# A change to a kernel

A Trainium2 kernel in Tile for eight cores. Each change is traced through the code before it is run; then its result is given, and at the end why.

## The inputs

From the reference program:

~~~python
kernel_name = 'mk_vit_tower_cls_d1_tok_img1024_r4_543267'
~~~

The reference program's inputs, by name, type and shape, before any split over the cores:

~~~text
x: bfloat16 [32, 3, 96, 96]
cls_tok: bfloat16 [1, 1, 256]
L0_tok_cls_token: bfloat16 [1, 1, 256]
L0_tok_cls_pos_embedding: bfloat16 [1, 1, 256]
L0_tok_ln1_g: bfloat16 [768]
L0_tok_ln1_b: bfloat16 [768]
L0_tok_W: bfloat16 [768, 256]
L0_tok_bias: bfloat16 [256]
L0_tok_ln2_g: bfloat16 [256]
L0_tok_ln2_b: bfloat16 [256]
L0_attn_W: bfloat16 [768, 256]
L0_attn_b: bfloat16 [768]
L0_ffn_centroids: bfloat16 [8, 256]
L0_ffn_ln_g: bfloat16 [8, 256]
L0_ffn_ln_b: bfloat16 [8, 256]
L0_ffn_w1: bfloat16 [8, 1024, 256]
L0_ffn_b1: bfloat16 [8, 1024]
L0_ffn_w2: bfloat16 [8, 256, 1024]
L0_ffn_b2: bfloat16 [8, 256]
~~~

## The kernel

This version passes the check below.

~~~python
import numpy as np
import ml_dtypes
from concourse import mybir
import concourse.bass as bass
BF = mybir.dt.bfloat16
F32 = mybir.dt.float32
FR = mybir.dt.float32r
F16 = mybir.dt.float16
OP = mybir.AluOpType
ACTF = mybir.ActivationFunctionType
AX = mybir.AxisListType
G8 = [list(range(8))]
CORES = ("core_a", "core_b", "hbm")
EPS = 1e-5
CAP = 48
NB = CAP // 16
T = 38
def input_shard_spec():
    return {
        "x": (CORES, None, None, None),
        "L0_ffn_ln_g": (CORES, None),
        "L0_ffn_ln_b": (CORES, None),
        "L0_ffn_w1": (CORES, None, None),
        "L0_ffn_b1": (CORES, None),
        "L0_ffn_w2": (CORES, None, None),
    }
def _consts():
    pos = np.arange(36)
    hy, wx = pos // 6, pos % 6
    omega = (1.0 / np.float32(10000.0) ** (np.arange(64, dtype=np.float32) / np.float32(63))).astype(np.float32)
    xx = wx[:, None].astype(np.float32) * omega[None]
    yy = hy[:, None].astype(np.float32) * omega[None]
    pe36 = np.concatenate([np.sin(xx), np.cos(xx), np.sin(yy), np.cos(yy)], 1)
    pe = np.zeros((128, 256), np.float32)
    t_of = np.arange(128) % 64
    i_of = np.arange(128) // 64
    valid = t_of < T
    for i in range(2):
        pe[64 * i + 2:64 * i + 38] = pe36
    nd = np.zeros((2, 128), np.float32)
    for b in range(2):
        nd[b] = valid & ((t_of >= 2) | ((b == 0) & (i_of == 0)))
    dup = lambda b, p: t_of[p] < 2 and not (b == 0 and i_of[p] == 0)
    L = np.zeros((3, 128, 128), np.float32)
    for li, (bs, bd) in enumerate(((0, 0), (0, 1), (1, 1))):
        for p in range(128):
            if not valid[p]:
                continue
            if dup(bd, p):
                if t_of[p] == 1 and bs == 0:
                    L[li, 0, p] = 1.0
                continue
            for q in range(128):
                if nd[bs, q] and (bs < bd or q < p):
                    L[li, q, p] = 1.0
    mask = np.zeros((128, T), np.float32)
    maskt = np.zeros((128, T), np.float32)
    delta = np.zeros((128, T), np.float32)
    s_of = np.arange(T)
    for p in range(128):
        t = t_of[p]
        if t < T:
            mask[p] = np.where(s_of > t, -1e30, 0.0)
            maskt[p] = np.where(t > s_of, -1e30, 0.0)
            delta[p, t] = 1.0
    bones = (i_of[:, None] == i_of[None, :]).astype(np.float32)
    ind = np.zeros((128, 384), np.float32)
    patch = (t_of >= 2) & valid
    ind[0, 128:256] = patch
    ind[1, 256:384] = patch
    ind[2, 256:384] = t_of == 0
    ind[3, 256:384] = t_of == 1
    ind[4, 256:384] = t_of == 1
    pe_hi = pe.astype(ml_dtypes.bfloat16).astype(np.float32)
    pe_lo = pe - pe_hi
    row0 = np.zeros((128, 256), np.float32)
    row0[0, 0:128] = 1.0
    row0[0, 128:256] = ~valid
    e256 = np.tile(256.0 * np.arange(8), (128, 1))
    cb = np.concatenate([ind, pe_hi, pe_lo, row0, mask, maskt, delta, bones, L[0], L[1], L[2], nd[0][:, None], nd[1][:, None], e256], 1)
    kmask = np.zeros((128, 4), np.float32)
    for p in range(128):
        kmask[p, (p % 64) // 16] = 1.0
    cf = np.concatenate([kmask, (nd.T - 1.0) * 1e4, np.tile(np.arange(8.0), (128, 1)), np.eye(128)], 1)
    io = np.tile((256 * np.arange(8)[:, None] + np.arange(CAP)[None]).reshape(-1), (128, 1))
    return cb.astype(ml_dtypes.bfloat16), cf.astype(np.float32), io.astype(np.float16)
def kernel(tc, ins, outs):
    nc = tc.nc
    ET = mybir.EngineType
    with tc.sbuf_pool(name="sb", bufs=1) as pool, tc.psum_pool(name="ps", bufs=8) as pp:
        with tc.manual_schedule(engines={ET.PE, ET.DVE, ET.Activation}):
            _body(tc, nc, ins, outs, pool, pp)
def _body(tc, nc, ins, outs, pool, pp):
    ins = {k: v[(slice(None),) * len(v.shape)] for k, v in ins.items()}
    out = outs[0][:, :, :]
    cb_np, cf_np, io_np = _consts()
    cb_d = nc.inline_tensor(cb_np, name="cbf")
    cf_d = nc.inline_tensor(cf_np, name="cf32")
    io_d = nc.inline_tensor(io_np, name="cio")
    V, S, P, PE, Y = nc.vector, nc.scalar, nc.gpsimd, nc.tensor, nc.sync
    R2 = range(2)
    def sb(shape, dt, name):
        return pool.tile(shape, dt, name=name)
    def ps1(shape, dt, name):
        return pp.tile(shape, dt, name=name, tag="g")
    xt = sb([72, 16, 96], BF, "xt")
    xw = sb([72, 6, 16, 16], BF, "xw")
    idb = sb([128, 128], BF, "idb")
    W = sb([128, 2, 3, 256], BF, "W")
    NCB = cb_np.shape[1]
    cb = sb([128, NCB], BF, "cb")
    cf = sb([128, cf_np.shape[1]], F32, "cf")
    io = sb([128, 8 * CAP], F16, "io")
    wq = sb([128, 6, 256], BF, "wq")
    w1 = sb([128, 8, 256], BF, "w1")
    w2 = sb([128, 2, 1024], BF, "w2")
    gb1 = sb([128, 2, 2, 3], BF, "gb1")
    vec = sb([5, 256], BF, "vec")
    b2t = sb([8, 256], BF, "b2t")
    tbias = sb([1, 256], BF, "tbias")
    rows = sb([128, 768], BF, "rows")
    cen = sb([8, 256], BF, "cen")
    fgb = sb([128, 2, 2], BF, "fgb")
    fb1 = sb([128, 8], BF, "fb1")
    zb = sb([128, 512], BF, "zb")
    onesr = sb([128, 128], FR, "onesr")
    xT = sb([128, 6, 4, 64], FR, "xT")
    xsq = sb([128, 6, 4, 64], FR, "xsq")
    gW = sb([128, 6, 258], FR, "gW")
    V.memset(zb[:], 0.0)
    P.memset(idb[:], 0.0)
    P.affine_select(out=idb[:], in_=idb[:], compare_op=OP.not_equal, fill=1.0, base=0, pattern=[[-1, 128]], channel_multiplier=1)
    V.memset(rows[:], 0.0)
    Y.dma_start(out=xt[:], in_=ins["x"].rearrange("b c (h p) w -> (b c h) p w", p=16))
    S.dma_start(out=gb1[:, 0], in_=ins["L0_tok_ln1_g"].rearrange("(a q c) -> q a c", a=2, c=3))
    Y.dma_start(out=W[:], in_=ins["L0_tok_W"].rearrange("(a q c) d -> q a c d", a=2, c=3))
    S.dma_start(out=gb1[:, 1], in_=ins["L0_tok_ln1_b"].rearrange("(a q c) -> q a c", a=2, c=3))
    S.dma_start(out=tbias[:], in_=ins["L0_tok_bias"].unsqueeze(0))
    S.preload_act_table_set("natural_log_exp_and_others")
    Y.dma_start(out=cb[:], in_=cb_d[:, :])
    for j, (nm_, ap) in enumerate((("L0_tok_ln2_g", None), ("L0_tok_ln2_b", None), ("cls_tok", 0), ("L0_tok_cls_token", 0), ("L0_tok_cls_pos_embedding", 0))):
        P.dma_start(out=vec[j:j + 1], in_=ins[nm_].unsqueeze(0) if ap is None else ins[nm_][0])
    Y.dma_start(out=wq[:], in_=ins["L0_attn_W"].rearrange("(n p) c -> p n c", p=128))
    Y.dma_start(out=rows[0:1, 0:768], in_=ins["L0_attn_b"].unsqueeze(0))
    Y.dma_start(out=cf[:], in_=cf_d[:, :])
    Y.dma_start(out=fgb[:, 0, :], in_=ins["L0_ffn_ln_g"][0].rearrange("(n p) -> p n", p=128))
    Y.dma_start(out=fgb[:, 1, :], in_=ins["L0_ffn_ln_b"][0].rearrange("(n p) -> p n", p=128))
    Y.dma_start(out=w1[:], in_=ins["L0_ffn_w1"][0].rearrange("(n p) d -> p n d", p=128))
    Y.dma_start(out=cen[:], in_=ins["L0_ffn_centroids"])
    Y.dma_start(out=w2[:], in_=ins["L0_ffn_w2"][0].rearrange("(n p) f -> p n f", p=128))
    Y.dma_start(out=io[:], in_=io_d[:, :])
    Y.dma_start(out=fb1[:], in_=ins["L0_ffn_b1"][0].rearrange("(n p) -> p n", p=128))
    Y.dma_start(out=b2t[:], in_=ins["L0_ffn_b2"])
    o = 0
    def cut(n):
        nonlocal o
        o += n
        return cb[:, o - n:o]
    ind = cut(384)[0:5]
    peh, pel = cut(256), cut(256)
    e0 = cut(128)
    inv0 = cut(128)
    mask, maskt, delta = cut(T), cut(T), cut(T)
    bones = cut(128)
    Lm = [cut(128) for _ in range(3)]
    ndc = [cut(1), cut(1)]
    e256 = cut(8)
    kmask = cf[:, 0:4]
    ndb = cf[:, 4:6]
    e8 = cf[:, 6:14]
    idf = cf[:, 14:142]
    xTp = xT[:].rearrange("p c b t -> p (c b) t")
    xsp = xsq[:].rearrange("p c b t -> p (c b) t")
    V.memset(xTp[:, :, 0:2].bitcast(F32), 0.0)
    V.memset(xTp[:, :, 38:64].bitcast(F32), 0.0)
    V.memset(xsp[:, :, 0:2].bitcast(F32), 0.0)
    V.memset(xsp[:, :, 38:64].bitcast(F32), 0.0)
    V.memset(onesr[:].bitcast(F32), 1.0)
    V.memset(gW[:, :, 256:258].bitcast(F32), 1.0)
    epst = sb([128, 2], F32, "epst")
    onesb = sb([1, 128], BF, "onesb")
    V.memset(onesb[:], 1.0)
    V.memset(epst[:, 0:1], EPS)
    V.memset(epst[:, 1:2], EPS * EPS)
    Vt = [sb([128, 16, 17], BF, f"Vt{b}") for b in R2]
    pat = sb([128, 16, 17], BF, "pat")
    P.memset(pat[:], 0.0)
    P.memset(pat[0:1, :, 16:17], 1.0)
    for b in R2:
        P.memset(Vt[b][:, :, 16:17], 1.0)
    wi = [0]
    def warm(n, on=None, w=128):
        src = zb[:, 0:w] if on is None else on
        d = ps1([128, src.shape[1]], F32, f"warm{wi[0]}")
        wi[0] += 1
        for _ in range(n):
            PE.matmul(d[:], lhsT=zb[:, 0:128], rhs=src, start=True, stop=True)
    def bits(t):
        return t[:].bitcast(BF).rearrange("p (n two) -> p n two", two=2)[:, :, 1]
    warm(26)
    xps = [ps1([128, 3, 4, 36], F32, f"xps{a}") for a in range(2)]
    xtv = xt[:].rearrange("q p (w z) -> q w p z", w=6)
    V.tensor_copy(xw[:, 0:3], xtv[:, 0:3])
    V.tensor_copy(xw[:, 3:6], xtv[:, 3:6])
    g1f = sb([128, 6], F32, "g1f")
    S.copy(g1f[:], gb1[:, 0].rearrange("p a c -> p (a c)"))
    Wv = W[:].rearrange("p a c d -> p (a c) d")
    b1f = gb1[:, 1].rearrange("p a c -> p (a c)")
    for a in range(2):
        for w in range(6):
            PE.matmul(xps[a][:, :, :, w::6].rearrange("p c b h -> p b c h"), lhsT=xw[:, w, a * 8:a * 8 + 8].rearrange("q p z -> q (p z)"),
                      rhs=idb[0:72, 0:72], start=True, stop=True)
        if a == 0:
            warm(2)
    ccp = ps1([128, 256], F32, "ccp")
    for k in range(6):
        PE.matmul(ccp[:], lhsT=b1f[:, k:k + 1].broadcast_to([128, 128]), rhs=Wv[:, k], start=(k == 0), stop=False)
    PE.matmul(ccp[:], lhsT=onesb[:], rhs=tbias[:], start=False, stop=True)
    def gwv(k):
        V.tensor_scalar(gW[:, k, 0:256], Wv[:, k], g1f[:, k:k + 1], None, OP.mult)
    def gws(k):
        S.activation(gW[:, k, 0:256], Wv[:, k], ACTF.Copy, scale=g1f[:, k:k + 1])
    def xte(k):
        V.tensor_copy(xT[:, 3 * k:3 * k + 3, :, 2:38], xps[k][:])
    def xse(k):
        S.activation(xsq[:, 3 * k:3 * k + 3, :, 2:38], xps[k][:], ACTF.Square)
    gwv(0), gwv(1), gwv(2), xte(0), xte(1)
    gws(3), gws(4), gws(5)
    cbs = sb([128, 256], F32, "cbs")
    xse(0)
    xse(1)
    S.copy(cbs[:], ccp[:])
    def rsq(dst, var, eps=None, scale=1.0, bias=0.0):
        S.activation(dst, var, ACTF.Ln, bias=epst[:, 0:1] if eps is None else eps, scale=scale)
        S.activation(dst, dst, ACTF.Exp, scale=-0.5, bias=bias)
    def each(shape, dt, name):
        return [sb(shape, dt, f"{name}{b}") for b in R2]
    F = [128, 256]
    C1 = [128, 1]
    nm, msq, var, r1, r2, ra = (each(C1, F32, n) for n in ("nm", "msq", "var", "r1", "r2", "ra"))
    epm = each(C1, F32, "epm")
    u, z, wg, h, att, h1 = (each(F, F32, n) for n in ("u", "z", "wg", "h", "att", "hh"))
    st = [[sb([128, 6], F32, f"st{s}{b}") for b in R2] for s in range(3)]
    mv = [[sb([128, 2], F32, f"mv{s}{b}") for b in R2] for s in range(2)]
    xs0 = each(F, BF, "xs0")
    xsT = each([128, 2, 128], BF, "xsT")
    q = each([128, 2, 128], BF, "q")
    k_ = each([128, 2, 128], BF, "k")
    km = each([128, 4, 2, 128], BF, "km")
    WT = sb([128, 2, 768], BF, "WT")
    wps = {}
    def pe_wt(c):
        wps[c] = ps1([128, 768], BF, f"wps{c}")
        for n in range(6):
            PE.transpose(wps[c][:, n * 128:(n + 1) * 128], wq[:, n, c * 128:(c + 1) * 128], idb[:])
    yps, xp, qp, kp, vp = {}, {}, {}, {}, {}
    qps = {}
    def xTb(t, k, b):
        return t[:, k, 2 * b:2 * b + 2].rearrange("p i t -> p (i t)")
    def pe_y(b):
        yps[b] = ps1([128, 258], F32, f"yps{b}")
        for k in range(6):
            PE.matmul(yps[b][:], lhsT=xTb(xT, k, b), rhs=gW[:, k], start=(k == 0), stop=(k == 5))
    def pe_q(b):
        qps[b] = ps1([128, 128], F32, f"qps{b}")
        for k in range(6):
            PE.matmul(qps[b][:], lhsT=xTb(xsq, k, b), rhs=onesr[:], start=(k == 0), stop=(k == 5))
    csp = ps1([128, 256], F32, "csp")
    csb = sb([128, 256], F32, "csb")
    yps[0] = ps1([128, 258], F32, "yps0")
    for k in range(3):
        PE.matmul(yps[0][:], lhsT=xTb(xT, k, 0), rhs=gW[:, k], start=(k == 0), stop=False)
    for j, k in enumerate((0, 3, 1, 4, 2, 5)):
        PE.matmul(csp[:], lhsT=onesr[:], rhs=gW[:, k, 0:256], start=(j == 0), stop=(j == 5))
    S.activation(csb[:], csp[:], ACTF.Copy, scale=-1.0 / 768)
    for k in range(3, 6):
        PE.matmul(yps[0][:], lhsT=xTb(xT, k, 0), rhs=gW[:, k], start=False, stop=(k == 5))
    pe_q(0)
    gbp = ps1([128, 2, 256], F32, "gbp")
    PE.matmul(gbp[:, 0], lhsT=ind[:, 128:256], rhs=vec[:], start=True, stop=True)
    PE.matmul(gbp[:, 1], lhsT=ind[:, 256:384], rhs=vec[:], start=True, stop=False)
    PE.matmul(gbp[:, 1], lhsT=idb[:], rhs=peh, start=False, stop=False)
    PE.matmul(gbp[:, 1], lhsT=idb[:], rhs=pel, start=False, stop=True)
    pe_y(1)
    pe_q(1)
    pe_wt(0)
    pe_wt(1)
    drep = sb([128, T, 8], BF, "drep")
    P.tensor_copy(drep[:], delta.unsqueeze(2).broadcast_to([128, T, 8]))
    fgf = sb([128, 2], F32, "fgf")
    P.tensor_copy(fgf[:], fgb[:, 0])
    fb1f = sb([128, 8], F32, "fb1f")
    cenm = sb([8, 1], F32, "cenm")
    cens = sb([8, 256], F32, "cens")
    cenc = sb([8, 256], F32, "cenc")
    w1u = sb([128, 2, 1024], BF, "w1u")
    w1T = sb([128, 2, 1024], BF, "w1T")
    w2T = sb([128, 8, 256], BF, "w2T")
    wp1, wp2 = {}, {}
    def pe_w1(c):
        wp1[c] = ps1([128, 1024], BF, f"w1p{c}")
        for n in range(8):
            PE.transpose(wp1[c][:, n * 128:(n + 1) * 128], w1[:, n, c * 128:(c + 1) * 128], idb[:])
    def pe_w2(hh):
        wp2[hh] = ps1([128, 4, 256], BF, f"w2p{hh}")
        for n in range(4):
            for c in range(2):
                PE.transpose(wp2[hh][:, n, c * 128:(c + 1) * 128], w2[:, c, (hh * 4 + n) * 128:(hh * 4 + n + 1) * 128], idb[:])
    def s_msq(b):
        S.activation(msq[b][:], yps[b][:, 256:257], ACTF.Square, scale=1.0 / 768)
    def v_nm(b):
        V.tensor_copy(nm[b][:], yps[b][:, 256:257])
    def v_var(b):
        V.tensor_scalar(epm[b][:], msq[b][:], -1.0, EPS, OP.mult, OP.add)
        V.scalar_tensor_tensor(var[b][:], qps[b][:, 0:1], 1.0 / 768, msq[b][:], OP.mult, OP.max)
    def v_u(b):
        V.scalar_tensor_tensor(u[b][:], csb[:], nm[b][:], yps[b][:, 0:256], OP.mult, OP.add)
    def r_ln1(b):
        rsq(r1[b][:], var[b][:], eps=epm[b][:])
    def v_z(b):
        V.scalar_tensor_tensor(z[b][:], u[b][:], r1[b][:], cbs[:], OP.mult, OP.add)
    def v_bs(s, b, t):
        V.bn_stats(st[s][b][:], t)
    def v_ba(s, b):
        V.bn_aggr(mv[s][b][:], st[s][b][:])
    def v_w(b):
        V.scalar_tensor_tensor(wg[b][:], z[b][:], mv[0][b][:, 0:1], GB[:, 0], OP.subtract, OP.mult)
    def v_h(b):
        V.scalar_tensor_tensor(h[b][:], wg[b][:], r2[b][:], GB[:, 1], OP.mult, OP.add)
    def v_xs0(b):
        V.tensor_scalar(xs0[b][:], h[b][:], mv[1][b][:, 0:1], ra[b][:], OP.subtract, OP.mult)
    def pe_xp(b):
        xp[b] = ps1([128, 2, 128], BF, f"xp{b}")
        for c in range(2):
            PE.transpose(xp[b][:, c], xs0[b][:, c * 128:(c + 1) * 128], idb[:])
    def ev_w1(eng, c, lo, hi):
        (V.tensor_copy if eng is V else S.copy)(w1u[:, c, lo:hi], wp1[c][:, lo:hi])
    def sc_w1(c):
        P.tensor_scalar(w1T[:, c], w1u[:, c], fgf[:, c:c + 1], None, OP.mult)
    GB = sb([128, 2, 256], F32, "GB")
    pe_w1(0)
    pe_w1(1)
    s_msq(0)
    v_nm(0)
    v_var(0)
    r_ln1(0)
    v_u(0)
    S.copy(GB[:], gbp[:])
    v_z(0)
    v_bs(0, 0, z[0][:])
    s_msq(1)
    v_nm(1)
    v_ba(0, 0)
    rsq(r2[0][:], mv[0][0][:, 1:2])
    v_w(0)
    warm(4, bits(wg[0]))
    v_var(1)
    r_ln1(1)
    v_u(1)
    v_h(0)
    S.copy(WT[:, 0], wps[0][:])
    v_z(1)
    warm(4, bits(z[1]))
    v_bs(1, 0, h[0][:])
    warm(4, bits(h[0]))
    v_bs(0, 1, z[1][:])
    v_ba(1, 0)
    rsq(ra[0][:], mv[1][0][:, 1:2])
    v_ba(0, 1)
    rsq(r2[1][:], mv[0][1][:, 1:2])
    v_w(1)
    warm(4, bits(wg[1]))
    v_xs0(0)
    pe_xp(0)
    S.copy(WT[:, 1], wps[1][:])
    v_h(1)
    S.copy(xsT[0][:], xp[0][:])
    v_bs(1, 1, h[1][:])
    v_ba(1, 1)
    rsq(ra[1][:], mv[1][1][:, 1:2])
    v_xs0(1)
    def pe_qk(b):
        kp[b] = ps1([128, 2, 128], F32, f"kp{b}")
        qp[b] = ps1([128, 2, 128], F32, f"qp{b}")
        for n in (2, 3, 0, 1):
            dst = (qp if n < 2 else kp)[b][:, n % 2]
            PE.matmul(dst, lhsT=rows[:, n * 128:(n + 1) * 128], rhs=e0, start=True, stop=False)
            for c in range(2):
                PE.matmul(dst, lhsT=WT[:, c, n * 128:(n + 1) * 128], rhs=xsT[b][:, c], start=False, stop=(c == 1))
    def pe_v(b):
        vp[b] = ps1([128, 256], F32, f"vp{b}")
        PE.matmul(vp[b][:], lhsT=e0, rhs=rows[:, 512:768], start=True, stop=False)
        for c in range(2):
            PE.matmul(vp[b][:], lhsT=xsT[b][:, c], rhs=WT[:, c, 512:768], start=False, stop=(c == 1))
    def s_Vt(b):
        S.copy(Vt[b][:, :, 0:16], vp[b][:].rearrange("p (h d) -> p h d", d=16))
    def v_km(b, v):
        V.tensor_scalar(km[b][:, v], k_[b][:], kmask[:, v:v + 1], None, OP.mult)
    def s_km(b):
        S.activation(km[b][:, 0], k_[b][:], ACTF.Copy, scale=kmask[:, 0:1])
    mrep = mask.unsqueeze(1).broadcast_to([128, 8, T])
    mtrep = maskt.unsqueeze(1).broadcast_to([128, 8, T])
    sps, stp, negm, Dm, PT = {}, {}, {}, {}, {}
    def pe_M(tab, b, r):
        t = tab[b, r] = ps1([128, 304], F32, f"{'s' if tab is sps else 't'}ps{b}{r}")
        PE.matmul(t[:], lhsT=idb[:], rhs=mrep if tab is sps else mtrep, start=True, stop=False, skip_group_check=True)
    def pe_S(b, r):
        rs = slice(64 * r, 64 * r + 64)
        t = sps[b, r]
        for hf in range(2):
            for i in range(2):
                os_ = slice(64 * i, 64 * i + 64)
                PE.matmul(t[os_, hf * 152:hf * 152 + 152], lhsT=q[b][rs, hf, os_], rhs=km[b][rs, :, hf, 64 * i:64 * i + T],
                          start=False, stop=(hf == 1), skip_group_check=True)
    def v_max(b, r):
        negm[b, r] = sb([128, 8], BF, f"negm{b}{r}")
        V.tensor_reduce(negm[b, r][:], sps[b, r][:].rearrange("p (a s) -> p a s", s=T), AX.X, OP.max, negate=True)
    def v_D(b, r):
        Dm[b, r] = sb([128, T, 8], BF, f"D{b}{r}")
        V.tensor_tensor(Dm[b, r][:], drep[:], negm[b, r][:].unsqueeze(1).broadcast_to([128, T, 8]), OP.mult)
    def pe_ST(b, r):
        rs = slice(64 * r, 64 * r + 64)
        t = stp[b, r]
        for hf in range(2):
            for i in range(2):
                os_ = slice(64 * i, 64 * i + 64)
                for v in range(4):
                    PE.matmul(t[os_, hf * 152 + v * T:hf * 152 + (v + 1) * T], lhsT=km[b][rs, v, hf, os_], rhs=q[b][rs, hf, 64 * i:64 * i + T],
                              start=False, stop=False, skip_group_check=True)
    def pe_D(b, r):
        t = stp[b, r]
        PE.matmul(t[:], lhsT=bones, rhs=Dm[b, r][:].rearrange("p t a -> p a t"), start=False, stop=True, skip_group_check=True)
    def s_exp(b, r):
        t = stp[b, r]
        PT[b, r] = sb([128, 8, T], BF, f"PT{b}{r}")
        S.activation(PT[b, r][:].rearrange("p a t -> p (a t)"), t[:], ACTF.Exp, scale=0.25)
    ops = {}
    def pe_AV(b, rr=(0, 1)):
        if -1 in rr:
            ops[b] = ps1([128, 272], F32, f"op{b}")
            PE.matmul(ops[b][:], lhsT=inv0, rhs=pat[:].rearrange("p h d -> p (h d)"), start=True, stop=False, skip_group_check=True)
        op = ops[b]
        for r in rr:
            for i in range(2 if r >= 0 else 0):
                ks = slice(64 * i, 64 * i + T)
                for rem in range(8):
                    hf, v = divmod(rem, 4)
                    hd = hf * 8 + r * 4 + v
                    PE.matmul(op[ks, hd * 17:hd * 17 + 17], lhsT=PT[b, r][ks, rem], rhs=Vt[b][ks, hd], start=False, stop=True, skip_group_check=True)
    rc = each([128, 16], F32, "rc")
    def v_att(b, j):
        oi = ops[b][:].rearrange("p (h d) -> p h d", d=17)
        if j == 0:
            V.reciprocal(rc[b][:], oi[:, :, 16])
        elif j == 1:
            V.tensor_tensor(att[b][:].rearrange("p (h d) -> p h d", d=16), oi[:, :, 0:16], rc[b][:].unsqueeze(2).broadcast_to([128, 16, 16]), OP.mult)
        else:
            (P if b == 0 else V).tensor_tensor(h1[b][:], h[b][:], att[b][:], OP.add)
    cT = sb([128, 2, 8], F32, "cT")
    def pe_cent():
        for c in range(2):
            PE.transpose(cTp[:, c], cenc[:, c * 128:(c + 1) * 128], idf[0:8, 0:8])
    pe_qk(0)
    S.copy(k_[0][:], kp[0][:])
    S.copy(q[0][:], qp[0][:])
    pe_M(sps, 0, 0), pe_M(sps, 0, 1)
    pe_xp(1)
    for v in (1, 2):
        v_km(0, v)
    V.tensor_copy(xsT[1][:], xp[1][:])
    v_km(0, 3)
    s_km(0)
    pe_v(0)
    s_Vt(0)
    pe_M(sps, 1, 0), pe_M(sps, 1, 1)
    pe_S(0, 0)
    pe_S(0, 1)
    ev_w1(S, 0, 0, 1024)
    sc_w1(0)
    v_max(0, 0)
    v_max(0, 1)
    pe_qk(1)
    S.copy(k_[1][:], kp[1][:])
    S.copy(q[1][:], qp[1][:])
    s_km(1)
    for v in (1, 2, 3):
        v_km(1, v)
    v_D(0, 0)
    v_D(0, 1)
    pe_M(stp, 0, 0), pe_M(stp, 0, 1)
    pe_ST(0, 0)
    pe_ST(0, 1)
    pe_v(1)
    s_Vt(1)
    S.activation(cens[:], cen[:], ACTF.Copy, scale=-1.0 / 256, accum_out=cenm[:])
    P.tensor_scalar(cenc[:], cen[:], cenm[:], None, OP.add)
    pe_S(1, 0)
    pe_S(1, 1)
    pe_D(0, 0)
    s_exp(0, 0)
    pe_D(0, 1)
    s_exp(0, 1)
    v_max(1, 0)
    v_max(1, 1)
    v_D(1, 0)
    v_D(1, 1)
    pe_M(stp, 1, 0), pe_M(stp, 1, 1)
    pe_ST(1, 0)
    pe_ST(1, 1)
    pe_AV(0, (-1,))
    pe_D(1, 0)
    s_exp(1, 0)
    pe_D(1, 1)
    s_exp(1, 1)
    pe_AV(0, (0, 1))
    v_att(0, 0)
    v_att(0, 1)
    pe_AV(1, (-1, 0))
    pe_AV(1, (1,))
    v_att(0, 2)
    v_att(1, 0)
    v_att(1, 1)
    cTp = ps1([128, 2, 8], F32, "cTp")
    pe_cent()
    V.tensor_copy(cT[:], cTp[:])
    S.activation(w1T[:, 1], wp1[1][:], ACTF.Copy, scale=fgf[:, 1:2])
    ev_w1(S, 1, 0, 1024)
    warm(3, w=512)
    mx8 = sb([128, 2, 8], F32, "mx8")
    mx = mx8[:, :, 0]
    ix8 = sb([128, 2, 8], mybir.dt.uint32, "ix8")
    lv = sb([128, 2, 2], F32, "lv")
    s2 = sb([128, 2], F32, "s2")
    slot = sb([128, 2], F32, "slot")
    hT = each([128, 2, 128], F32, "hT")
    ge = each([128, 8], F32, "ge")
    t1 = each([128, 8], F32, "tt")
    m2 = each(C1, F32, "mm")
    ns2 = each(C1, F32, "ns2")
    oh = each([128, 8], BF, "oh")
    Pm = each([128, 8 * CAP], BF, "Pm")
    xn = each(F, BF, "xn")
    base = each(F, F32, "base")
    hp, rawp, posp = {}, {}, {}
    def pe_hT(b):
        hp[b] = ps1([128, 2, 128], F32, f"hp{b}")
        for c in range(2):
            PE.transpose(hp[b][:, c], h1[b][:, c * 128:(c + 1) * 128], idf)
        S.copy(hT[b][:], hp[b][:])
    def pe_raw(b):
        rawp[b] = ps1([128, 8], F32, f"rawp{b}")
        for c in range(2):
            PE.matmul(rawp[b][:], lhsT=hT[b][:, c], rhs=cT[:, c], start=(c == 0), stop=(c == 1))
    def v_bn3(b):
        V.bn_stats(st[2][b][:], h1[b][:])
    def v_lv(b):
        V.bn_aggr(lv[:, b], st[2][b][:])
    def v_oh(b, j):
        if j == 0:
            V.max(mx8[:, b], rawp[b][:])
        elif j == 1:
            V.max_index(ix8[:, b], mx8[:, b], rawp[b][:])
        else:
            V.tensor_tensor(oh[b][:], e8, ix8[:, b, 0:1].broadcast_to([128, 8]), OP.is_equal)
    def pe_pos(b):
        posp[b] = ps1([128, 8], F32, f"posp{b}")
        PE.matmul(posp[b][:], lhsT=idb[:], rhs=e256, start=True, stop=False)
        if b == 1:
            PE.matmul(posp[b][:], lhsT=Lm[1], rhs=oh[0][:], start=False, stop=False)
        PE.matmul(posp[b][:], lhsT=Lm[2 * b], rhs=oh[b][:], start=False, stop=True)
    def v_slot(b, j):
        if j == 0:
            V.tensor_tensor_reduce(out=t1[b][:], in0=oh[b][:], in1=posp[b][:], scale=1.0, scalar=0.0, op0=OP.mult, op1=OP.add, accum_out=slot[:, b:b + 1])
        else:
            V.tensor_scalar(Pm[b][:], io[:], slot[:, b:b + 1], None, OP.is_equal)
    def pe_b1():
        b1p = ps1([128, 8], F32, "b1p")
        for f in range(8):
            for c in range(2):
                PE.matmul(b1p[:, f:f + 1], lhsT=w1u[:, c, f * 128:(f + 1) * 128], rhs=fgb[:, 1, c:c + 1], start=(c == 0), stop=(c == 1))
        return b1p
    def s_rs2():
        S.activation(s2[:], lv[:, :, 1], ACTF.Ln, bias=epst[:, 1:2], scale=1.0 + EPS)
        for b in R2:
            S.activation(s2[:, b:b + 1], s2[:, b:b + 1], ACTF.Exp, scale=-0.5, bias=ndb[:, b:b + 1])
    def v_ns2(b):
        V.scalar_tensor_tensor(ns2[b][:], lv[:, b, 0:1], -1.0, s2[:, b:b + 1], OP.mult, OP.mult)
    def s_xn(b):
        S.activation(xn[b][:], h1[b][:], ACTF.Identity, scale=s2[:, b:b + 1], bias=ns2[b][:])
    dp = {}
    pe_hT(0)
    v_att(1, 2)
    v_bn3(1)
    v_bn3(0)
    v_lv(1)
    v_lv(0)
    pe_hT(1)
    warm(1, w=512)
    pe_raw(0)
    pe_raw(1)
    s_rs2()
    v_oh(0, 0)
    v_oh(0, 1)
    v_ns2(0)
    v_oh(1, 0)
    v_ns2(1)
    v_oh(1, 1)
    v_oh(0, 2)
    v_oh(1, 2)
    warm(1, w=256)
    pe_pos(0)
    pe_pos(1)
    s_xn(0)
    s_xn(1)
    v_slot(0, 0)
    v_slot(1, 0)
    v_slot(0, 1)
    v_slot(1, 1)
    cntp = ps1([128, 8], F32, "cntp")
    PE.matmul(cntp[:], lhsT=ndc[0].broadcast_to([128, 128]), rhs=oh[0][:], start=True, stop=False)
    PE.matmul(cntp[:], lhsT=ndc[1].broadcast_to([128, 128]), rhs=oh[1][:], start=False, stop=True)
    pe_w2(0)
    S.copy(w2T[:, 0:4], wp2[0][:])
    cmx = sb([128, 1], F32, "cmx")
    send = [sb([128, 8, CAP], BF, "send0"), sb([128, 8, CAP + 2], BF, "send1")]
    V.tensor_reduce(cmx[:], cntp[:], AX.X, OP.max)
    V.tensor_copy(send[1][:, :, CAP:CAP + 2], cmx[:].unsqueeze(2).broadcast_to([128, 8, 2]))
    for c in R2:
        dp[c] = ps1([128, 8 * CAP], F32, f"dp{c}")
        for b in R2:
            PE.matmul(dp[c][:], lhsT=xn[b][:, c * 128:(c + 1) * 128], rhs=Pm[b][:], start=(b == 0), stop=(b == 1))
    b1p = pe_b1()
    recv = [sb([128, 8, CAP], BF, "recv0"), sb([128, 8, CAP + 2], BF, "recv1")]
    ysend = [sb([128, 256], BF, f"ysend{k}") for k in range(NB)]
    yr = [sb([128, 256], BF, f"yr{k}") for k in range(NB)]
    fin = each([128, 8, 256], BF, "fin")
    mine = each(F, BF, "mine")
    def extra(r):
        pmx, sx = [], sb([128, 2], F32, f"x{r}slot")
        V.tensor_scalar(sx[:], slot[:], float(-CAP * r), None, OP.add)
        for b in R2:
            pmx.append(sb([128, 8 * CAP], BF, f"x{r}Pm{b}"))
            V.tensor_scalar(pmx[b][:], io[:], sx[:, b:b + 1], None, OP.is_equal)
        sendx = sb([128, 8, 2 * CAP], BF, f"x{r}send")
        recvx = sb([128, 8, 2 * CAP], BF, f"x{r}recv")
        for c in R2:
            dpx = ps1([128, 8 * CAP], F32, f"x{r}dp{c}")
            for b in R2:
                PE.matmul(dpx[:], lhsT=xn[b][:, c * 128:(c + 1) * 128], rhs=pmx[b][:], start=(b == 0), stop=(b == 1))
            V.tensor_copy(sendx[:, :, c * CAP:(c + 1) * CAP], dpx[:].rearrange("p (e j) -> p e j", j=CAP))
        with tc.collective(replica_groups=G8, shared_outs=[recvx[:]], sems=1) as cc:
            n = cc.remote_dma_broadcast_einops(recvx[:], sendx[:], remote_sem=cc.sems[0], rearrange="R p S f -> S p R f")
            cc.wait_inc(cc.sems[0], n, acquire=[recvx[:]])
        hidx = sb([128, 8, 8 * CAP], BF, f"x{r}hid")
        for f in range(8):
            fpx = ps1([128, 8 * CAP], F32, f"x{r}fp{f}")
            for c in R2:
                PE.matmul(fpx[:], lhsT=w1T[:, c, f * 128:(f + 1) * 128], rhs=recvx[:, :, c * CAP:(c + 1) * CAP], start=(c == 0), stop=(c == 1))
            V.tensor_scalar(hidx[:, f], fpx[:], fb1f[:, f:f + 1], 0.0, OP.add, OP.max)
        ysx = sb([128, NB, 256], BF, f"x{r}ys")
        yrx = sb([128, NB, 256], BF, f"x{r}yr")
        for k in range(NB):
            ypx = ps1([128, 256], F32, f"x{r}yp{k}")
            for f in range(8):
                PE.matmul(ypx[:], lhsT=hidx[:, f].rearrange("p (q k) -> p k q", k=NB)[:, k], rhs=w2T[:, f], start=(f == 0), stop=(f == 7))
            V.tensor_copy(ysx[:, k], ypx[:])
        with tc.collective(replica_groups=G8, shared_outs=[yrx[:]], sems=1) as cc:
            n = cc.remote_dma_broadcast_einops(yrx[:], ysx[:], remote_sem=cc.sems[0], rearrange="R (S a) k d -> S (R a) k d")
            cc.wait_inc(cc.sems[0], n, acquire=[yrx[:]])
        for b in R2:
            ptx = ps1([128, NB, 128], BF, f"x{r}pt{b}")
            for k in range(NB):
                PE.transpose(ptx[:, k], pmx[b][:].rearrange("p (q k) -> p k q", k=NB)[:, k], idb[:])
            pmtx = sb([128, NB, 128], BF, f"x{r}pmt{b}")
            V.tensor_copy(pmtx[:], ptx[:])
            fox = ps1([128, 256], F32, f"x{r}fo{b}")
            for k in range(NB):
                PE.matmul(fox[:], lhsT=pmtx[:, k], rhs=yrx[:, k], start=(k == 0), stop=(k == NB - 1))
            V.scalar_tensor_tensor(mine[b][:], fox[:], alpha[:, b:b + 1], mine[b][:], OP.mult, OP.add)
    with tc.collective(replica_groups=G8, shared_outs=[recv[0][:], recv[1][:]] + [t[:] for t in yr] + [t[:] for t in fin], sems=6 + NB) as cc:
        sems = cc.sems
        for c in range(2):
            dst = send[c][:, :, 0:CAP]
            src = dp[c][:].rearrange("p (e j) -> p e j", j=CAP)
            if c == 0:
                V.tensor_copy(dst, src)
            else:
                S.copy(dst, src)
        nr = [cc.remote_dma_broadcast_einops(recv[c][:], send[c][:], remote_sem=sems[0 if c == 0 else 5 + NB], rearrange="R p S f -> S p R f") for c in R2]
        for c in R2:
            cc.wait_inc(sems[0 if c == 0 else 5 + NB], nr[c], acquire=[recv[c][:]])
        flag = sb([1, 1], mybir.dt.int32, "flag")
        r3 = sb([128, 2], F32, "r3")
        alpha = sb([128, 2], F32, "alpha")
        nr3 = sb([128, 2], F32, "nr3")
        def tail(f):
            if f == 0:
                rsq(r3[:], lv[:, :, 1])
            elif f == 2:
                V.tensor_tensor(alpha[:], mx, r3[:], OP.mult)
                V.tensor_scalar(alpha[:], alpha[:], -80.0, None, OP.max)
                V.scalar_tensor_tensor(nr3[:], lv[:, :, 0], -1.0, r3[:], OP.mult, OP.mult)
                V.tensor_scalar(r3[:], r3[:], 1.0, None, OP.add)
            elif f == 3:
                S.activation(alpha[:], alpha[:], ACTF.Exp, scale=-1.0)
            elif f == 4:
                V.tensor_scalar(alpha[:], alpha[:], 1.0, None, OP.add)
                V.reciprocal(alpha[:], alpha[:])
            elif f == 7:
                S.copy(PmT[:], ptp[:])
        V.tensor_tensor(fb1f[:], b1p[:], fb1[:], OP.add)
        pe_w2(1)
        S.copy(w2T[:, 4:8], wp2[1][:])
        ptp = ps1([128, 2, NB, 128], BF, "ptp")
        for b in R2:
            for k in range(NB):
                PE.transpose(ptp[:, b, k], Pm[b][:].rearrange("p (q k) -> p k q", k=NB)[:, k], idb[:])
        PmT = sb([128, 2, NB, 128], BF, "PmT")
        ohp = ps1([8, 2, 128], BF, "ohp")
        for b in R2:
            PE.transpose(ohp[:, b], oh[b][:], idb[:])
        ohT = sb([8, 2, 128], BF, "ohT")
        V.tensor_copy(ohT[:], ohp[:])
        hid = sb([128, 8, 8, CAP], BF, "hid")
        yp = {}
        fps = {}
        def pe_w1f(f, c):
            if c == 0:
                fps[f] = ps1([128, 8 * CAP], F32, f"fp{f}")
            PE.matmul(fps[f][:], lhsT=w1T[:, c, f * 128:(f + 1) * 128], rhs=recv[c][:, :, 0:CAP], start=(c == 0), stop=(c == 1))
        def ev_f(f):
            hv = hid[:, f].rearrange("p r j -> p (r j)")
            if f % 2 == 0:
                V.tensor_scalar(hv, fps[f][:], fb1f[:, f:f + 1], 0.0, OP.add, OP.max)
            else:
                S.activation(hv, fps[f][:], ACTF.Relu, bias=fb1f[:, f:f + 1])
        def pe_y2(k, f):
            if f == 0:
                yp[k] = ps1([128, 256], F32, f"yp{k}")
            PE.matmul(yp[k][:], lhsT=hid[:, f].rearrange("p r j -> p (r j)").rearrange("p (q k) -> p k q", k=NB)[:, k], rhs=w2T[:, f], start=(f == 0), stop=(f == 7))
        nk = {}
        def send_y(k):
            (V.tensor_copy if k != 1 else S.copy)(ysend[k][:], yp[k][:])
            nk[k] = cc.remote_dma_broadcast_einops(yr[k][:], ysend[k][:], remote_sem=sems[5 + k], rearrange="R (S a) d -> S (R a) d")
        for f in (0, 1):
            pe_w1f(f, 0)
        for f in range(8):
            if f > 1:
                pe_w1f(f, 0)
            pe_w1f(f, 1)
            ev_f(f)
            tail(f)
            if f >= 3:
                pe_y2(0, f - 3)
        flagf = sb([1, 1], F32, "flagf")
        V.tensor_reduce(flagf[:], recv[1][0:1, :, CAP], AX.X, OP.max)
        V.tensor_copy(flag[:], flagf[:])
        for b in R2:
            S.activation(base[b][:], h1[b][:], ACTF.Identity, scale=r3[:, b:b + 1], bias=nr3[:, b:b + 1])
        for f in range(2):
            pe_y2(1, f)
        for f in range(5, 8):
            pe_y2(0, f)
        send_y(0)
        for f in range(2, 8):
            pe_y2(1, f)
        send_y(1)
        for f in range(8):
            pe_y2(2, f)
        send_y(2)
        ov_ = out.rearrange("(r b i) t d -> b i t r d", i=2, b=2)
        ns = []
        fo = [ps1([128, 256], F32, f"fo{b}") for b in R2]
        for b in R2:
            PE.matmul(fo[b][:], lhsT=ohT[:, b], rhs=b2t[:], start=True, stop=False)
        for k in range(NB):
            cc.wait_inc(sems[5 + k], nk[k], acquire=[yr[k][:]])
            for b in R2:
                PE.matmul(fo[b][:], lhsT=PmT[:, b, k], rhs=yr[k][:], start=False, stop=(k == NB - 1))
        for b in R2:
            V.scalar_tensor_tensor(mine[b][:], fo[b][:], alpha[:, b:b + 1], base[b][:], OP.mult, OP.add)
            for i in R2:
                sl = slice(64 * i, 64 * i + T)
                ns.append(cc.remote_dma_broadcast_einops(fin[b][sl], mine[b][sl], remote_sem=sems[1 + 2 * b + i], repeat="R p f -> S p R f"))
        for b in R2:
            for i in R2:
                cc.wait_inc(sems[1 + 2 * b + i], ns[2 * b + i], acquire=[fin[b][64 * i:64 * i + T]])
                Y.dma_start(out=ov_[b, i], in_=fin[b][64 * i:64 * i + T])
    cnt = nc.values_load(flag[0:1, 0:1], min_val=0, max_val=146)
    with tc.If(cnt > CAP):
        extra(1)
        with tc.If(cnt > 2 * CAP):
            extra(2)
            with tc.If(cnt > 3 * CAP):
                extra(3)
        fin2 = each([128, 8, 256], BF, "finx")
        for b in R2:
            with tc.collective(replica_groups=G8, shared_outs=[fin2[b][:]], sems=1) as cc:
                n = cc.remote_dma_broadcast_einops(fin2[b][:], mine[b][:], remote_sem=cc.sems[0], repeat="R p f -> S p R f")
                cc.wait_inc(cc.sems[0], n, acquire=[fin2[b][:]])
            for i in R2:
                Y.dma_start(out=ov_[b, i], in_=fin2[b][64 * i:64 * i + T])
~~~

## The check

Each version is built for the chip and then run in the instruction-level simulator with its race detector on. The run must end, and the outputs must be finite and agree with the reference within bounds. A version can fail by a data race, a semaphore race, a deadlock, NaN or inf, wrong values, a read of memory that it has not written, or a refusal by the build. The simulator fills memory that was never written with NaN and refuses most reads of bytes that still belong to an earlier tile. Tile gives a tile its slot at its first write; tiles of one tag take their slots in the order in which the code first writes them, while other ready work may be reordered; a deadlock over slots is found when the kernel is built.

## Change 1, to the kernel above

~~~diff
--- before.py
+++ after.py
@@ -213,9 +213,10 @@
         if a == 0:
             warm(2)
     ccp = ps1([128, 256], F32, "ccp")
-    for k in range(6):
-        PE.matmul(ccp[:], lhsT=b1f[:, k:k + 1].broadcast_to([128, 128]), rhs=Wv[:, k], start=(k == 0), stop=False)
-    PE.matmul(ccp[:], lhsT=onesb[:], rhs=tbias[:], start=False, stop=True)
+    def pe_cc(ks):
+        for k in ks:
+            PE.matmul(ccp[:], lhsT=b1f[:, k:k + 1].broadcast_to([128, 128]), rhs=Wv[:, k], start=(k == 0), stop=False)
+    pe_cc((0, 1))
     def gwv(k):
         V.tensor_scalar(gW[:, k, 0:256], Wv[:, k], g1f[:, k:k + 1], None, OP.mult)
     def gws(k):
@@ -224,12 +225,12 @@
         V.tensor_copy(xT[:, 3 * k:3 * k + 3, :, 2:38], xps[k][:])
     def xse(k):
         S.activation(xsq[:, 3 * k:3 * k + 3, :, 2:38], xps[k][:], ACTF.Square)
-    gwv(0), gwv(1), gwv(2), xte(0), xte(1)
+    P.tensor_scalar(gW[:, 2, 0:256], Wv[:, 2], g1f[:, 2:3], None, OP.mult)
+    gwv(0), gwv(1), xte(0), xte(1)
     gws(3), gws(4), gws(5)
     cbs = sb([128, 256], F32, "cbs")
     xse(0)
     xse(1)
-    S.copy(cbs[:], ccp[:])
     def rsq(dst, var, eps=None, scale=1.0, bias=0.0):
         S.activation(dst, var, ACTF.Ln, bias=epst[:, 0:1] if eps is None else eps, scale=scale)
         S.activation(dst, dst, ACTF.Exp, scale=-0.5, bias=bias)
@@ -267,15 +268,13 @@
             PE.matmul(qps[b][:], lhsT=xTb(xsq, k, b), rhs=onesr[:], start=(k == 0), stop=(k == 5))
     csp = ps1([128, 256], F32, "csp")
     csb = sb([128, 256], F32, "csb")
-    yps[0] = ps1([128, 258], F32, "yps0")
-    for k in range(3):
-        PE.matmul(yps[0][:], lhsT=xTb(xT, k, 0), rhs=gW[:, k], start=(k == 0), stop=False)
     for j, k in enumerate((0, 3, 1, 4, 2, 5)):
         PE.matmul(csp[:], lhsT=onesr[:], rhs=gW[:, k, 0:256], start=(j == 0), stop=(j == 5))
     S.activation(csb[:], csp[:], ACTF.Copy, scale=-1.0 / 768)
-    for k in range(3, 6):
-        PE.matmul(yps[0][:], lhsT=xTb(xT, k, 0), rhs=gW[:, k], start=False, stop=(k == 5))
+    pe_y(0)
     pe_q(0)
+    pe_cc((2, 3, 4, 5))
+    PE.matmul(ccp[:], lhsT=onesb[:], rhs=tbias[:], start=False, stop=True)
     gbp = ps1([128, 2, 256], F32, "gbp")
     PE.matmul(gbp[:, 0], lhsT=ind[:, 128:256], rhs=vec[:], start=True, stop=True)
     PE.matmul(gbp[:, 1], lhsT=ind[:, 256:384], rhs=vec[:], start=True, stop=False)
@@ -283,7 +282,13 @@
     PE.matmul(gbp[:, 1], lhsT=idb[:], rhs=pel, start=False, stop=True)
     pe_y(1)
     pe_q(1)
+    mrp = ps1([1, 128], F32, "mrp")
+    for k in range(6):
+        PE.matmul(mrp[:], lhsT=onesr[:, 0:1], rhs=xTb(xT, k, 1), start=(k == 0), stop=(k == 5))
+    csr = sb([1, 256], FR, "csr")
+    mrs = sb([1, 128], FR, "mrs")
     pe_wt(0)
+    PE.matmul(yps[1][:, 0:256], lhsT=mrs[:], rhs=csr[:], start=False, stop=True, skip_group_check=True)
     pe_wt(1)
     drep = sb([128, T, 8], BF, "drep")
     P.tensor_copy(drep[:], delta.unsqueeze(2).broadcast_to([128, T, 8]))
@@ -318,7 +323,7 @@
     def r_ln1(b):
         rsq(r1[b][:], var[b][:], eps=epm[b][:])
     def v_z(b):
-        V.scalar_tensor_tensor(z[b][:], u[b][:], r1[b][:], cbs[:], OP.mult, OP.add)
+        V.scalar_tensor_tensor(z[b][:], u[0][:] if b == 0 else yps[1][:, 0:256], r1[b][:], cbs[:], OP.mult, OP.add)
     def v_bs(s, b, t):
         V.bn_stats(st[s][b][:], t)
     def v_ba(s, b):
@@ -344,35 +349,36 @@
     v_nm(0)
     v_var(0)
     r_ln1(0)
+    S.copy(cbs[:], ccp[:])
     v_u(0)
     S.copy(GB[:], gbp[:])
+    S.activation(csr[:], csp[0:1, :], ACTF.Copy, scale=-1.0 / 768)
     v_z(0)
     v_bs(0, 0, z[0][:])
     s_msq(1)
-    v_nm(1)
+    S.copy(mrs[:], mrp[:])
     v_ba(0, 0)
     rsq(r2[0][:], mv[0][0][:, 1:2])
     v_w(0)
-    warm(4, bits(wg[0]))
+    warm(2, bits(wg[0]))
     v_var(1)
     r_ln1(1)
-    v_u(1)
     v_h(0)
     S.copy(WT[:, 0], wps[0][:])
+    S.copy(WT[:, 1], wps[1][:])
     v_z(1)
-    warm(4, bits(z[1]))
+    warm(2, bits(z[1]))
     v_bs(1, 0, h[0][:])
-    warm(4, bits(h[0]))
+    warm(2, bits(h[0]))
     v_bs(0, 1, z[1][:])
     v_ba(1, 0)
     rsq(ra[0][:], mv[1][0][:, 1:2])
     v_ba(0, 1)
     rsq(r2[1][:], mv[0][1][:, 1:2])
     v_w(1)
-    warm(4, bits(wg[1]))
+    warm(2, bits(wg[1]))
     v_xs0(0)
     pe_xp(0)
-    S.copy(WT[:, 1], wps[1][:])
     v_h(1)
     S.copy(xsT[0][:], xp[0][:])
     v_bs(1, 1, h[1][:])
~~~

### Trace

1. The diff in order.
 - `ccp`: the six-matmul loop becomes `pe_cc(ks)`, with k=0,1 issued first; k=2..5 and the `tbias` matmul move behind `pe_q(0)`. One PSUM tile of tag "g".
 - `gW[:, 2, 0:256]` moves from Vector to GpSimd.
 - `S.copy(cbs[:], ccp[:])` moves behind `r_ln1(0)`.
 - The split `yps[0]` chain becomes `pe_y(0)`, issued after `csp`.
 - New PSUM tile `mrp` [1,128]; new SBUF tiles `csr` [1,256] and `mrs` [1,128], both float32r.
 - New matmul into `yps[1][:, 0:256]` between `pe_wt(0)` and `pe_wt(1)`.
 - `v_z(1)` reads `yps[1]` instead of `u[1]`; `v_nm(1)` and `v_u(1)` go.
 - New `S.activation(csr[:], csp[0:1, :], ...)` and `S.copy(mrs[:], mrp[:])`; `S.copy(WT[:, 1], ...)` moves earlier; four warm counts go from 4 to 2.

2. The `ccp` group. k=0 has `start=True`, k=1..5 and the bias matmul `start=False`, and the last has `stop=True`. Does another group between the two parts clear its bits? `csp`, `yps0` and `qps0` are written in between. The Trainium skill's PSUM page says that a first_mm matmul clears only its own 2 KiB bank in the quadrants written. Each tile of tag "g" has its own bank while live, and `ccp` lives until the copy to `cbs`. The sum therefore stays whole.

3. `gW` on GpSimd. Operands are `Wv` (SBUF bf16), `g1f` (SBUF fp32, a [128,1] scalar) and `gW` (SBUF float32r). There is no PSUM operand. Writer before reader: `S.copy(g1f...)` and the DMA of `W` come earlier, and the matmuls with k=2 come later in the code, so Tile draws the waits. Columns 256:258 come from an earlier memset on other bytes. This is legal.

4. The moved `cbs` copy. First reader: `v_z(0)`, after `v_u(0)` and the GB copy. The copy precedes it in the code and follows the last `ccp` matmul, so the read gets written bytes.

5. Bank slots. First writes by PE in code order: warm0, xps0, warm1, xps1, ccp, csp, yps0, qps0 take eight. Then gbp, yps1, qps1 and mrp can take the slots of warm0, xps0, warm1 and xps1. xps0 and xps1 are released by `xte` and `xse`, which wait on nothing later. wps0, wps1, w1p0 and w1p1 can take the slots of ccp, csp, yps0 and qps0. ccp's reader `S.copy(cbs)` stands behind `s_msq(0)` and `r_ln1(0)`, which need yps0 and qps0, already written. csp's last reader, the `csr` activation, stands behind the GB copy, whose gbp is written before wps0. `v_u(0)` and `v_var(0)` release yps0 and qps0. No cycle appears from slots alone.

6. `mrp`. `lhsT=onesr[:, 0:1]` is [128,1] and `rhs=xTb(xT, k, 1)` is [128,128], giving [1,128] over six accumulating steps. `onesr` is memset and `xT` is filled by `xte` and the pad memsets. It holds the per-token sums of batch 1. `mrs` copies it, and its only PSUM operand is read by ScalarE, which is allowed.

7. The new matmul's operands. Does anything write `mrs` and `csr` before it?
 Quoted order: `csr = sb([1, 256], FR, "csr")`, `mrs = sb([1, 128], FR, "mrs")`, `pe_wt(0)`, then `PE.matmul(yps[1][:, 0:256], lhsT=mrs[:], rhs=csr[:], start=False, stop=True, skip_group_check=True)`. These are plain statements of `_body`, executed on the spot, not bodies of a function called later.
 The only writer of `csr` is `S.activation(csr[:], csp[0:1, :], ACTF.Copy, scale=-1.0 / 768)`, after `S.copy(GB[:], gbp[:])`. The only writer of `mrs` is `S.copy(mrs[:], mrp[:])`, after `s_msq(1)`. Both stand behind the definitions of `s_msq`, `v_nm` and the rest, and behind `pe_w1(0)` and `pe_w1(1)`.
 In traced order the matmul therefore reads both tiles before any instruction has written them.

8. Could an order across engines still rescue it? Tile derives dependencies from the access history at the time each instruction is traced. At the matmul the history of `mrs` and `csr` is empty, so no read-after-write edge exists. When the ScalarE writes are traced they find an earlier reader and get a write-after-read edge: they must wait for the matmul. That orders the pair the wrong way on every schedule. PE is also under manual schedule, so the matmul keeps its place between the two `pe_wt` calls. No memset of these two names exists anywhere.

9. Which form does the failure take? The tiles are allocated by `tile()` but receive a slot only at a first write, and none precedes the read. The bytes are either unbacked or never written under that name. The pool has bufs=1, and each name is its own tag, so no earlier tile legitimately supplies them. A race is unlikely, because the later writes are ordered after the read. NaN could follow in `yps[1]` and `z[1]`, but only after the unwritten read itself.

10. The rest. `v_z(1)` reads one PSUM tensor (`yps[1]`) with `cbs` in SBUF and a pointer scalar, which is legal. The added product is the rank-one form of the removed `v_u(1)`: sums times -1/768 column sums, so its arithmetic would match. `s_msq(1)` reads column 256, outside 0:256. `nm[1]` and `u[1]` lose their writers but also their readers. `WT[:, 1]` is copied after `pe_wt(1)`.

11. Forecast. Slots, bank bits and the GpSimd move close. The matmul that reads `mrs` and `csr` ahead of their only writers does not: it is certain on every schedule. The first failure expected is a read of unwritten memory; a build complaint or deadlock over the missing slot is the less likely form.

Verdict before the run: it reads memory that it has not written, or goes out of bounds (chance of passing: 3 in 100).

### Result

The version read memory that it had not written, or went out of bounds.

~~~text
concourse.bass_interp.WorkerFailure: Worker process crashed during simulation: 1 (exit code 1), 2 (exit code 1), 3 (exit code 1), 4 (exit code 1), 5 (exit code 1), 6 (exit code 1), 7 (exit code 1), 8 (exit code 1)
Worker 1 raised RuntimeError: Attempt to read data for sbuf tensor mrs_336 (id: 83) accessed memory that's uninitialized
(The other workers' errors are in this exception's `raised`, and on stderr.)
~~~

## Trying a fix

Step 7 found this fault: `mrs_336` in the message is the tile `mrs`, read as `lhsT` by the matmul into `yps[1][:, 0:256]` before `S.copy(mrs[:], mrp[:])`. The matmul must follow both writers, `csr` included, and precede `v_z(1)`; directly behind the `mrs` copy satisfies both.

~~~diff
--- before.py
+++ after.py
@@ -289,5 +289,4 @@
     mrs = sb([1, 128], FR, "mrs")
     pe_wt(0)
-    PE.matmul(yps[1][:, 0:256], lhsT=mrs[:], rhs=csr[:], start=False, stop=True, skip_group_check=True)
     pe_wt(1)
     drep = sb([128, T, 8], BF, "drep")
@@ -358,4 +357,5 @@
     s_msq(1)
     S.copy(mrs[:], mrp[:])
+    PE.matmul(yps[1][:, 0:256], lhsT=mrs[:], rhs=csr[:], start=False, stop=True, skip_group_check=True)
     v_ba(0, 0)
     rsq(r2[0][:], mv[0][0][:, 1:2])
~~~

Both operands now have traced writers, so Tile makes the matmul wait for them, and `v_z(1)` waits for the matmul. ScalarE reaches those writers needing only matmuls issued earlier, and four released banks serve `wps0` to `w1p1`, so no slot cycle appears. The bits of `yps1` remain set, so the product adds. The remaining risk is float32r rounding of the rank-one term, or a fault hidden behind the first read. Chance of passing: 87 in 100.

The patched version passed the check.

The run confirms that moving the one matmul behind both writers is enough; the patched version was not run on a chip. The patch cures the fault and keeps the whole change. It gives up only the product's place between `pe_wt(0)` and `pe_wt(1)`: it now follows `pe_w1(1)`. Any line behind the `mrs` copy and ahead of `v_z(1)` would also put the writers first.

## Why change 1 failed

Tile builds dependencies from accesses already traced, so outside a loop Tile gives a read a wait only on a writer that the code names before it; the kernel's code and Tile's access tracking give that rule. Before the change, `v_u(1)` made the correction from `csb` and `nm[1]`, both written on earlier lines.

A chip would be harmed too (not run): the matmul would add a product of whatever bytes SBUF held to `yps[1]`, and `v_z(1)` would carry it into `z[1]`.

The trace in hindsight. The forecast was right. Steps 7 and 8 decided it and hold.

Step 9 left the form open between unbacked and unwritten bytes; the message settles it as an uninitialized read. The run also shows that the build let the program through, which settles step 11's doubt about a build complaint or deadlock. Step 5's slot walk stopped at w1p1 and did not trace the manual PE order to its end; the patched version, which builds and passes, shows no deadlock over slots. Step 10's claim that the rank-one product replaces `v_u(1)` fits the patched version, which keeps it and agrees with the reference within bounds.

To carry over. When a Tile change adds a tile, or moves a read or a write of one, find the statements that write the bytes and check that they are traced before each read that needs them, whichever engine reads. Helper functions defined in between make an immediate PE call look later than it is.
